# A change to a kernel

A Trainium2 kernel in raw Bass. Each change is traced through the code before it is run; then its result is given, and at the end why.

## The inputs

From the reference program:

~~~python
kernel_name = 'mk_hybrid_d1_jaxref_r4_33d7ad'
~~~

The reference program's inputs, by name, type and shape:

~~~text
L0_attn_a_x: float32 [8, 1024, 256]
L0_attn_a_wq: float32 [256, 256]
L0_attn_a_bq: float32 [256]
L0_attn_a_wk: float32 [256, 256]
L0_attn_a_bk: float32 [256]
L0_attn_a_wv: float32 [256, 256]
L0_attn_a_bv: float32 [256]
L0_attn_a_wo: float32 [256, 256]
L0_attn_a_bo: float32 [256]
L0_attn_a_w3d: float32 [3, 256]
L0_attn_a_b3d: float32 [3]
L0_attn_b_Wkqv: float32 [16, 256, 48]
L0_attn_b_bkqv: float32 [16, 48]
L0_ffn_W_r: float32 [256, 256]
L0_ffn_W_k: float32 [256, 256]
L0_ffn_W_v: float32 [256, 256]
L0_ffn_mu_r: float32 [256]
L0_ffn_mu_k: float32 [256]
~~~

## The kernel

This version passes the check below. Parts that the changes do not touch are left out, as marked.

~~~python
from contextlib import ExitStack
import concourse.bass as bass
from concourse import mybir
F32 = mybir.dt.float32
BF16 = mybir.dt.bfloat16
ALU = mybir.AluOpType
ACT = mybir.ActivationFunctionType
AX = mybir.AxisListType
P = 128
B, S, C = 8, 1024, 256
H, HD = 16, 16
NT = S // P
NC = C // P
HALF = S // 2
TPH = HALF // P
GH = 4
NG = H // GH
# ... lines 18 to 23 left out
VC = C + 4
POS, ONE = C, C + 3
VW = HD + 1
# ... lines 27 to 34 left out
KEY_PIECES = [(kt, P * kt, HALF) for kt in range(TPH)] + \
             [(kt, max(HALF, P * kt), S) for kt in range(NT)]
DIAGONAL = [q0 == P * kt for kt, q0, _ in KEY_PIECES]
NTH_DIAGONAL = [sum(DIAGONAL[:m]) for m in range(len(KEY_PIECES))]
QUERY_PIECES = [(i, 0, P * (i + 1)) for i in range(TPH)] + \
               [(i, 0, HALF) for i in range(TPH, NT)] + \
               [(i, HALF, P * (i + 1)) for i in range(TPH, NT)]
NP = len(KEY_PIECES)
assert NP == len(QUERY_PIECES) == 12
NS = NG * NP
LEAD = NP + 2
PIECES = B * NS
SLOTS = PIECES + LEAD + 4
GROUPS = B * NG
X_BUFFERS = 3
# ... lines 50 to 107 stand in the diff
        for key, first, count, step, after in stage_jobs(s, n, h):
            delay[key] = after
            parts += [(start + first + step * k, key, k, k == count - 1) for k in range(count)]
    parts.sort(key=lambda part: part[0])
    rows = [(4 * NP * (g + 1) + 1, ("maxima", g)) for g in range(GROUPS)]
# ... lines 113 to 132 stand in the diff
                    free[bank[key]] = NEVER
# ... lines 134 to 152 stand in the diff
P1_COLS = sum(S - P * j for j in range(NT))
def bass_hybrid(nc, x, wq, bq, wk, bk, wv, bv, wo, bo, w3d, b3d, wkqv, bkqv, w_r, w_k, w_v,
                mu_r, mu_k, out):
    parts_dram = nc.dram_tensor("parts_dram", [B, 2, NHT, 3, HD, H8, S], BF16, kind="Internal").ap()
    nc.disable_value_cache = True
    with ExitStack() as ctx:
        def sb(name, shape, dt=F32):
            return ctx.enter_context(nc.sbuf_tensor(name, shape, dt))
        def psum(name):
            return ctx.enter_context(nc.psum_tensor(name, [P, HALF], F32))
        def sem(name):
            return ctx.enter_context(nc.semaphore(name))
# ... lines 165 to 167 left out
        o_bank = psum("o_bank")
        ident = sb("ident", [P, P])
        identb = sb("identb", [P, P], BF16)
        mask = sb("mask", [P, HALF])
        wvp = sb("wvp", [P, NC, C + 3])
        bias_vp = sb("bias_vp", [P, C + 3])
        wrT = sb("wrT", [P, NC, C])
        wkT = sb("wkT", [P, NC, C])
        wvT = sb("wvT", [P, NC, C])
        wkq = sb("wkq", [P, NC, 2, NHT, HD, H8])
        wv3 = sb("wv3", [P, NC, H, HD])
        bv3 = sb("bv3", [P, H, HD])
        cols = sb("cols", [P, 10])
        BV, MUR, MUK, BKQ = 0, 2, 4, 6
        xs = [sb(f"xs{k}", [P, NT, C]) for k in range(X_BUFFERS)]
        xh = sb("xh", [P, TPH, C])
        xt = sb("xt", [P, NC, XO + S])
        st = sb("st", [P, 2, TPH, 6])
        mv = sb("mv", [P, 2, TPH, 2])
        var_eps = sb("var_eps", [P, 2, TPH])
        rstd = sb("rstd", [P, 2, TPH])
        minus_half = sb("minus_half", [P, TPH])
        vp = sb("vp", [P, NT, VC])
        neg_pos = sb("neg_pos", [P, NT, 3])
        pb = sb("pb", [P, 3, S])
# ... lines 193 to 204 stand in the diff
        piece_max = sb("piece_max", [P, GH, NP])
# ... lines 206 to 225 stand in the diff
        setup_full, setup_taken = sem("setup_full"), sem("setup_taken")
        x_loaded = [[sem(f"x_loaded{k}{h}") for h in range(2)] for k in range(X_BUFFERS)]
        out_stored = [sem(f"out_stored{h}") for h in range(2)]
        ln_step, rstd_ready, xh_ready, tr_full, xt_ready = (
            sem(n) for n in ("ln_step", "rstd_ready", "xh_ready", "tr_full", "xt_ready"))
        v1_full, vp_ready, neg_ready, pb_full, pb_ready = (
            sem(n) for n in ("v1_full", "vp_ready", "neg_ready", "pb_full", "pb_ready"))
        sq_ready, sum_ready, dist2_ready, log_done, dist_done, p1_exp, p1_sel, pv1_full, rinv_done, x1_done = (
            sem(n) for n in ("sq_ready", "sum_ready", "dist2_ready", "log_done", "dist_done", "p1_exp", "p1_sel",
                             "pv1_full", "rinv_done", "x1_done"))
        (diff_done, xr_ready, xk_ready, k_full, r_full, kr_ready, ka_ready, rexp_done, rlog_done,
         th_ready, v_full, tm_ready, x_added) = (
            sem(n) for n in (
                "diff_done", "xr_ready", "xk_ready", "k_full", "r_full", "kr_ready", "ka_ready",
                "rexp_done", "rlog_done", "th_ready", "v_full", "tm_ready", "x_added"))
        kq_full, x32_ready, hi_done, rest_done, mid_done, lo_done, v3_full, v3_ready = (
            sem(n) for n in ("kq_full", "x32_ready", "hi_done", "rest_done", "mid_done", "lo_done",
                             "v3_full", "v3_ready"))
        part_stored = [sem(f"part_stored{k}") for k in range(2)]
        stack_ready = [sem(f"stack_ready{r}") for r in range(STACKS)]
        max_full, max_free, c_step, negmax_ready, negmaxT_full, negmaxT_ready, crow_ready = (
            sem(n) for n in ("max_full", "max_free", "c_step", "negmax_ready", "negmaxT_full",
                             "negmaxT_ready", "crow_ready"))
        s_full, exp_done, sel_done, pv_done, ot_ready, on_full, rsum_done, on_ready, xb_added = (
            sem(n) for n in ("s_full", "exp_done", "sel_done", "pv_done", "ot_ready",
# ... lines 251 to 256 stand in the diff
        x_tok = x.rearrange("b (t p) c -> b p t c", p=P)
        out_tok = out.rearrange("b (t p) c -> b p t c", p=P)
        def dve_statistics(at, s, n, h):
            dve, q = nc.vector, LN_AT[s, n, h]
            r, src = q % 2, xs[n % X_BUFFERS]
            base = 3 * q
            for t in range(TPH):
                yield at(t)
                if s == "att1":
                    if t == 0:
                        dve.wait_ge(x_loaded[n % X_BUFFERS][h], 16 * (n // X_BUFFERS + 1))
                elif s == "ffn2":
                    dve.wait_ge(x1_done, 8 * n + TPH * h + t + 1)
                elif s == "proj3":
                    dve.wait_ge(x_added, 2 * FFN_AT["ffn2", n, h] + t // 2 + 1)
                elif t == 0:
                    dve.wait_ge(xb_added, 8 * n + 2 * (NG - 1) + h + 1)
                last = dve.bn_stats(st[:, r, t, :], src[:, TPH * h + t, :])
            last.then_inc(ln_step, 1)
            yield at(TPH)
            if q >= 2:
                dve.wait_ge(xh_ready, TPH * (q - 1))
            dve.wait_ge(ln_step, base + 1).then_inc(stats_seen, 1)
            for t in range(TPH):
                last = dve.bn_aggr(mv[:, r, t, :], st[:, r, t, :])
# ... lines 282 to 293 stand in the diff
            for t in range(TPH):
                yield at(7 + t)
                pool.tensor_scalar(xh[:, t, :], src[:, TPH * h + t, :], mv[:, r, t, 0:1], rstd[:, r, t:t + 1],
# ... lines 297 to 315 stand in the diff
                yield PARTS_AT["tr", s, n, h, c][0]
                nc.tensor.wait_ge(xh_ready, TPH * (q + 1))
                bank = side_job(("tr", s, n, h, c), xt_ready, 2 * q + c + 1)
                for t in range(TPH):
                    mm = nc.tensor.transpose(bank[:, P * t:P * (t + 1)], xh[:, t, P * c:P * (c + 1)],
                                             ident[:, :])
                mm.then_inc(tr_full, 1)
        def dve_values1(n):
            dve = nc.vector
            for t in range(NT):
                yield EMPTIED_AT["values1", "att1", n, 0, t]
                dve.wait_ge(v1_full, 8 * n + t + 1)
                dve.tensor_tensor(vp[:, t, 0:C + 3], side_of("values1", "att1", n, 0, t)[:, 0:C + 3], bias_vp[:, :],
                                  ALU.add).then_inc(vp_ready, 1)
                if t % TPH == TPH - 1:
                    h = t // TPH
                    yield EMPTIED_AT["values1", "att1", n, 0, t]
                    dve.wait_ge(vp_ready, 8 * n + t + 1)
                    if n > 0:
                        dve.wait_ge(p1_exp, NP * n)
                    dve.tensor_scalar(neg_pos[:, TPH * h:TPH * (h + 1), :],
                                      vp[:, TPH * h:TPH * (h + 1), POS:POS + 3], -1.0, None,
                                      ALU.mult).then_inc(neg_ready, 1)
        def dve_distances(at, n):
            dve = nc.vector
            for p in range(NP):
                kt, q0, q1 = KEY_PIECES[p]
                w = q1 - q0
# ... lines 344 to 346 left out
                dve.scalar_tensor_tensor(out=sq[:, p % 2, 0, 0:w], in0=sq[:, p % 2, 0, 0:w],
                                         scalar=TINY, in1=sq[:, p % 2, 2, 0:w],
                                         op0=ALU.max, op1=ALU.add).then_inc(dist2_ready, 1)
        def dve_residuals(n):
            dve = nc.vector
            for t in range(NT):
                yield EMPTIED_AT["attend", "att1", n, 0, t]
                bank = side_of("attend", "att1", n, 0, t)
                dve.wait_ge(pv1_full, 8 * n + t + 1)
# ... lines 356 to 358 left out
                dve.scalar_tensor_tensor(out=res, in0=bank[:, 0:C], scalar=rinv1[:, t:t + 1], in1=res,
                                         op0=ALU.mult, op1=ALU.add).then_inc(x1_done, 1)
        def act_positions(n):
            for k in range(6):
                h, c = divmod(k, 3)
                yield EMPTIED_AT["positions", "att1", n, 0, k]
                nc.scalar.wait_ge(pb_full, 6 * n + k + 1)
                nc.scalar.activation(pb[:, c, HALF * h:HALF * (h + 1)], side_of("positions", "att1", n, 0, k)[:, :],
                                     ACT.Copy).then_inc(pb_ready, 1)
        def act_distances(at, n):
            act = nc.scalar
            def square(p, c):
                kt, q0, q1 = KEY_PIECES[p]
                w = q1 - q0
                if c == 0:
# ... lines 374 to 381 stand in the diff
                    mm.then_inc(sq_ready, 1)
                if c == 2:
                    mm.then_inc(third_ready, 1)
            def transform(p, k):
                kt, q0, q1 = KEY_PIECES[p]
                w = q1 - q0
                d = sq[:, p % 2, 0, 0:w]
                at = P1_AT[kt] + q0 - P * kt
                if k == 0:
                    act.wait_ge(dist2_ready, NP * n + p + 1)
                    act.activation(d, d, ACT.Ln).then_inc(log_done, 1)
                elif k == 1:
                    act.wait_ge(log_done, NP * n + p + 1)
                    act.activation(d, d, ACT.Exp, scale=0.5).then_inc(dist_done, 1)
# ... lines 396 to 401 stand in the diff
                for k in range(3):
                    if p < NP:
                        yield at(PIECE_AT[p] + PIECE_TIME[p] * 2 * k // 6)
                        square(p, k)
                    if p > 0:
                        yield at(PIECE_AT[p] + PIECE_TIME[p] * (2 * k + 1) // 6)
                        transform(p - 1, k)
        def pool_att1(at, n):
            pool = nc.gpsimd
            def select(p):
                kt, q0, _ = KEY_PIECES[p]
                block = p1[:, P1_AT[kt]:P1_AT[kt] + P]
                pool.wait_ge(p1_exp, NP * n + p + 1).then_inc(p1_seen, 1)
                pool.affine_select(out=block, in_=block, compare_op=ALU.is_ge, fill=0.0, base=0,
                                   pattern=[[1, P]], channel_multiplier=-1).then_inc(p1_sel, 1)
            for p in range(NP + 2):
# ... lines 418 to 420 left out
                if p < NP:
                    yield at(PIECE_AT[p] + PIECE_TIME[p] * 3 // 6)
                    w = KEY_PIECES[p][2] - KEY_PIECES[p][1]
                    pool.wait_ge(sq_ready, NP * n + p + 1)
                    pool.tensor_tensor(sq[:, p % 2, 0, 0:w], sq[:, p % 2, 0, 0:w],
                                       sq[:, p % 2, 1, 0:w], ALU.add).then_inc(sum_ready, 1)
        def pe_values1(n):
            pe = nc.tensor
            for t in range(NT):
                job = "values1", "att1", n, 0, t
                yield PARTS_AT[job][0]
                if t % TPH == 0:
                    pe.wait_ge(xt_ready, 2 * LN_AT["att1", n, t // TPH] + 2)
                bank = side_job(job, vp_ready, 8 * n + t + 1)
                for c in range(NC):
                    mm = pe.matmul(bank[:, 0:C + 3], xt[:, c, XO + P * t:XO + P * (t + 1)], wvp[:, c, :],
                                   start=(c == 0), stop=(c == NC - 1))
                mm.then_inc(v1_full, 1)
        def pe_positions(n):
            pe = nc.tensor
            for k in range(6):
                h, c = divmod(k, 3)
                job = "positions", "att1", n, 0, k
# ... lines 444 to 446 left out
                for t in range(TPH):
                    mm = pe.transpose(bank[:, P * t:P * (t + 1)],
                                      vp[:, TPH * h + t, POS + c:POS + c + 1].to_broadcast([P, P]),
                                      ident[:, :])
                mm.then_inc(pb_full, 1)
        def pe_attend(n):
            pe = nc.tensor
            for t in range(NT):
                job = "attend", "att1", n, 0, t
                yield PARTS_AT[job][0]
                m = t + 1 if t < TPH else TPH + t + 1
                pe.wait_ge(p1_exp, NP * n + m)
                pe.wait_ge(p1_sel, NT * n + t + 1)
                bank = side_job(job, x1_done, 8 * n + t + 1)
                for kt in range(t + 1):
                    yield PARTS_AT[job][kt // 2]
                    at = P1_AT[kt] + P * (t - kt)
                    mm = pe.matmul(bank[:, 0:VC], p1[:, at:at + P], vp[:, kt, :],
                                   start=(kt == 0), stop=(kt == t))
                mm.then_inc(pv1_full, 1)
        def pool_ffn(at, s, n, h):
            pool, f, src = nc.gpsimd, FFN_AT[s, n, h], xs[n % X_BUFFERS]
# ... lines 469 to 493 stand in the diff
            for c in range(NC):
                yield at(19 + 2 * c)
                if f > 0:
                    dve.wait_ge(k_full, 2 * f)
                dve.wait_ge(diff_done, 2 * f + c + 1)
                last = dve.scalar_tensor_tensor(
                    out=xk[:, c, :], in0=xr[:, c, :], scalar=cols[:, MUK + c:MUK + c + 1],
                    in1=before[:, c, :], op0=ALU.mult, op1=ALU.add)
# ... lines 502 to 519 stand in the diff
            act, f = nc.scalar, FFN_AT[s, n, h]
# ... lines 521 to 534 stand in the diff
                elif k == 1:
                    act.wait_ge(rexp_done, job)
                    act.activation(r, r, ACT.Ln, bias=1.0).then_inc(rlog_done, 1)
                else:
                    act.wait_ge(rlog_done, job)
                    act.activation(r, r, ACT.Exp, scale=-1.0).then_inc(th_ready, 1)
            for j in range(2):
                yield EMPTIED_AT["keys", s, n, h, j]
                relu_k(j)
            for j, k, late in ((0, 0, 0), (0, 1, 1), (1, 0, 0), (0, 2, 3), (1, 1, 2), (1, 2, 4)):
                yield EMPTIED_AT["receptance", s, n, h, j] + late
                sigmoid(j, k)
        def pe_ffn(s, n, h):
            pe, f = nc.tensor, FFN_AT[s, n, h]
            for j in range(2):
                job = "keys", s, n, h, j
                yield PARTS_AT[job][0]
                pe.wait_ge(xk_ready, f + 1)
                bank = side_job(job, kr_ready, 2 * f + j + 1)
                for c in range(NC):
                    yield PARTS_AT[job][c]
                    mm = pe.matmul(bank[:, :], wkT[:, c, P * j:P * (j + 1)], xk[:, c, :],
                                   start=(c == 0), stop=(c == NC - 1))
                mm.then_inc(k_full, 1)
            for name, lhs, rhs, full, taken, ready, value in (
                    ("receptance", xr, wrT, r_full, rexp_done, xr_ready, f + 1),
                    ("products", ka, wvT, v_full, tm_ready, ka_ready, 2 * f + 2)):
                for j in range(2):
# ... lines 563 to 566 left out
                    for t in range(2):
                        yield PARTS_AT[job][t]
                        for c in range(NC):
                            mm = pe.matmul(bank[:, C * t:C * (t + 1)],
                                           lhs[:, c, P * (2 * j + t):P * (2 * j + t + 1)], rhs[:, c, :],
                                           start=(c == 0), stop=(c == NC - 1))
                    mm.then_inc(full, 1)
        def dve_proj3(at, n):
# ... lines 575 to 589 stand in the diff
            act = nc.scalar
            for j in range(8):
# ... lines 592 to 609 stand in the diff
                    parts_dram[n, kq, ht].rearrange("r d h n -> (d h) r n")[:, :, HALF * h:HALF * (h + 1)],
                    parts[:, j % 2, :, :]).then_inc(part_stored[j % 2], 16)
            for group in range(NG * n, NG * n + (1 if n else STACKS)):
                sp_stack(group)
        def pe_proj3(n):
            pe = nc.tensor
            for j in range(8):
                h, kq, ht = j // 4, (j // NHT) % 2, j % NHT
                job = "project", "proj3", n, 0, j
                yield PARTS_AT[job][0]
                pe.wait_ge(xt_ready, 2 * LN_AT["proj3", n, h] + 2)
                bank = side_job(job, x32_ready, 8 * n + j + 1)
                for c in range(NC):
                    yield PARTS_AT[job][c]
                    mm = pe.matmul(bank[:, :], wkq[:, c, kq, ht, :, :],
                                   xt[:, c, XO + HALF * h:XO + HALF * (h + 1)],
                                   start=(c == 0), stop=(c == NC - 1))
                mm.then_inc(kq_full, 1)
        def pe_values3(n):
            for j in range(4):
                job = "values3", "proj3", n, 0, j
                yield PARTS_AT[job][0]
                bank = side_job(job, v3_ready, 4 * n + j + 1)
                for t in range(2):
                    yield PARTS_AT[job][t]
                    at = P * (2 * j + t)
                    for c in range(NC):
                        mm = nc.tensor.matmul(bank[:, C * t:C * (t + 1)], xt[:, c, XO + at:XO + at + P],
                                              wv3[:, c, :, :], start=(c == 0), stop=(c == NC - 1))
                mm.then_inc(v3_full, 1)
        def dve_values3(at, n):
            for j in range(4):
# ... lines 642 to 645 left out
                for t in range(2):
                    last = nc.vector.tensor_tensor(
# ... lines 648 to 650 left out
                last.then_inc(v3_ready, 1)
# ... lines 652 to 656 left out
        def sp_store(n, h):
            nc.sync.wait_ge(x_added, 2 * FFN_AT["ffn4", n, h] + 2)
            nc.sync.dma_start(out_tok[n][:, TPH * h:TPH * (h + 1), :],
                              xs[n % X_BUFFERS][:, TPH * h:TPH * (h + 1), :]).then_inc(out_stored[h], 16)
        def sp_stack(group):
# ... lines 662 to 664 left out
            if group >= STACKS:
                nc.sync.wait_ge(s_full, GH * NP * (group - STACKS + 1))
            for k in range(2):
                nc.sync.wait_ge(part_stored[k], 64 * n + 64)
            src = parts_dram[n]
# ... lines 670 to 679 left out
        emptied = [None, None, None]
        def side_of(*job):
            return side[BANK[job]]
        def side_job(job, taken, value):
            k = BANK[job]
            if emptied[k] is not None:
                nc.tensor.wait_ge(*emptied[k])
            emptied[k] = (taken, value)
            return side[k]
        def pe_att3(u):
# ... lines 690 to 692 left out
            if 0 <= t < PIECES:
# ... lines 694 to 696 left out
                tile, k0, k1 = QUERY_PIECES[m]
# ... lines 698 to 700 left out
                pe.matmul(max_bank[u % MAX_BANKS][:, 0:k1 - k0], qs[r][0:KROWS, j, P * tile:P * (tile + 1)],
                          ks[r][0:KROWS, j, k0:k1], start=True, stop=True).then_inc(max_full, 1)
            if 0 <= e < PIECES:
# ... lines 704 to 706 left out
                kt, q0, q1 = KEY_PIECES[m]
# ... lines 708 to 711 left out
                pe.matmul(exp_bank[k % EXP_BANKS][:, 0:q1 - q0], ks[r][:, j, P * kt:P * (kt + 1)],
                          qs[r][:, j, q0:q1], start=True, stop=True).then_inc(s_full, 1)
            if j == GH - 1 and 1 <= e <= PIECES:
                g, m = divmod(e - 1, NP)
                n = g // NG
                kt, q0, q1 = KEY_PIECES[m]
# ... lines 718 to 720 left out
                pe.wait_ge(exp_done, GH * e)
                if DIAGONAL[m]:
                    pe.wait_ge(sel_done, NT * g + NTH_DIAGONAL[m] + 1)
                if kt == 0:
                    pe.wait_ge(ot_ready, 2 * g + h)
                for j in range(GH):
                    mm = pe.matmul(o_bank[32 * j:32 * j + VW, q0 - HALF * h:q1 - HALF * h],
                                   v3[n % 2][:, kt, GH * (g % NG) + j, :], pt[:, (e - 1) % 2, j, 0:q1 - q0],
                                   start=(kt == 0), stop=(q1 - q0 == P), skip_group_check=True)
                mm.then_inc(pv_done, 1)
        def act_att3(u):
# ... lines 732 to 734 left out
            if 0 <= e < PIECES:
                m = e % NP
                kt, q0, q1 = KEY_PIECES[m]
# ... lines 738 to 743 left out
        def dve_att3(u):
            dve = nc.vector
            t, j = divmod(u, GH)
            if 0 <= t < PIECES:
                g, m = divmod(t, NP)
                tile, k0, k1 = QUERY_PIECES[m]
# ... lines 750 to 759 left out
                if m == NP - 1 and j == GH - 1:
# ... lines 761 to 764 left out
                    dve.tensor_scalar(neg_max[:, 0, :, :], piece_max[:, :, 0:NT], -1.0, None,
                                      ALU.mult).then_inc(c_step, 1)
                    dve.wait_ge(c_step, 2 * g + 2)
                    dve.scalar_tensor_tensor(out=neg_max[:, 1, :, :], in0=piece_max[:, :, 0:NT],
                                             scalar=-1.0, in1=neg_max[:, 0, :, :], op0=ALU.mult,
                                             op1=ALU.subtract).then_inc(negmax_ready, 1)
        def pool_att3(u):
# ... lines 772 to 774 left out
            if j == 0 and 0 <= e < PIECES and DIAGONAL[e % NP]:
                block = pt[:, e % 2, :, 0:P]
                pool.wait_ge(exp_done, GH * (e + 1)).then_inc(exp_seen, 1)
                pool.affine_select(out=block, in_=block, compare_op=ALU.is_ge, fill=0.0, base=0,
                                   pattern=[[0, GH], [1, P]], channel_multiplier=-1).then_inc(sel_done, 1)
        def sp_att3(u):
# ... lines 781 to 785 left out
            if j == 0 and late == 35 and 0 <= n < B - 2:
                for h in range(2):
                    sp_store(n, h)
                for h in range(2):
                    if n + X_BUFFERS < B:
                        sp_load(n + X_BUFFERS, h)
        def pe_maxima(g):
# ... lines 793 to 795 left out
            for c in range(2):
                mm = nc.tensor.transpose(bank[0:GH * NT, P * c:P * (c + 1)],
                                         neg_max[:, c, :, :].rearrange("p j t -> p (j t)"), identb[:, :])
            mm.then_inc(negmaxT_full, 1)
        def dve_maxima(g):
            yield EMPTIED_AT["maxima", g]
# ... lines 802 to 804 left out
            bank = side_of("maxima", g)[:, :].bitcast(BF16)
            nc.vector.tensor_copy(neg_maxT[:, :, :],
                                  bank[0:GH * NT, 0:2 * P].rearrange("p (c n) -> p c n", c=2)
                                  ).then_inc(negmaxT_ready, 1)
        def sp_maxima(g):
            yield EMPTIED_AT["maxima", g] + 1
            r = g % STACKS
            nc.sync.wait_ge(negmaxT_ready, g + 1)
            for c in range(2):
                nc.sync.dma_start(qs[r][KROWS + c:KROWS + c + 1, :, :], neg_maxT[:, c, :]
                                  ).then_inc(crow_ready, 16)
# ... lines 816 to 830 stand in the diff
            dve, k = nc.vector, 2 * g + h
            dve.wait_ge(on_full, k + 1)
            o = side_of("output", g, h)[:, :].rearrange("p (t j d) -> p t j d", t=TPH, j=GH)
            if k > 0:
                dve.wait_ge(on_ready, k)
            dve.reciprocal(rsum[:, :, :], o[:, :, :, HD]).then_inc(rsum_done, 1)
# ... lines 837 to 839 left out
            dve.tensor_tensor(on[:, :, :, :], o[:, :, :, 0:HD],
                              rsum[:, :, :].unsqueeze(3).to_broadcast([P, TPH, GH, HD]),
                              ALU.mult).then_inc(on_ready, 1)
        def pool_output(g, h):
            yield EMPTIED_AT["output", g, h] + 2
            n, c0 = g // NG, GH * HD * (g % NG)
            nc.gpsimd.wait_ge(on_ready, 2 * g + h + 1)
            nc.gpsimd.wait_ge(x_added, 2 * FFN_AT["ffn2", n, h] + 2)
            x_half = xs[n % X_BUFFERS][:, TPH * h:TPH * (h + 1), c0:c0 + GH * HD]
            nc.gpsimd.tensor_tensor(x_half, x_half, on[:, :, :, :].rearrange("p t j d -> p t (j d)"),
                                    ALU.add).then_inc(xb_added, 1)
        def schedule(attention, maxima, output, stage):
            parts = [maxima(g) for g in range(GROUPS) if maxima]
            parts += [output(g, h) for g in range(GROUPS) for h in range(2) if output]
            parts += [part for start, s, n, h in STAGES for part in stage(clock(start), s, n, h)]
# ... lines 855 to 864 stand in the diff
        def _(sp):
            for k, w in enumerate((wv, wo, w_r, w_k, w_v)):
                sp.dma_start(raw[:, k, :, :], w.rearrange("(a p) c -> p a c", p=P)).then_inc(raw_loaded, 16)
            sp.dma_start(raw3d, w3d).then_inc(raw_loaded, 16)
            for a in range(NC):
                sp.dma_start(raw_kqv[:, a, :, :],
# ... lines 871 to 873 left out
            sp.dma_start(rows[:, 3 * C:3 * C + H * 48],
                         bkqv.rearrange("(a h) f -> a (h f)", a=1)).then_inc(rows_loaded, 16)
            sp.dma_start(bo_all, bo.rearrange("(a n) -> a n", a=1).to_broadcast([P, C])).then_inc(rows_loaded, 16)
            sp.dma_start(bias_vp[:, C:C + 3],
# ... lines 878 to 883 left out
            schedule(sp_att3, sp_maxima, None, lambda at, s, n, h: [sp_proj3(at, n)] if s == "proj3" and h == 0 else [])
            for n in range(B - 2, B):
                for h in range(2):
                    sp_store(n, h)
            for h in range(2):
                sp.wait_ge(out_stored[h], 16 * B)
        @block.gpsimd
        def _(pool):
            for m in (ident, identb, mask):
# ... lines 893 to 901 left out
            pool.memset(xt[:, :, XO - 1:XO], 0.0).then_inc(consts_ready, 1)
# ... lines 903 to 915 left out
        def _(act):
# ... lines 917 to 923 left out
        def _(dve):
# ... lines 925 to 939 left out
            for dst in (wvp, wrT, wkT, wvT):
                for a in range(NC):
                    dve.wait_ge(setup_full, job + 1)
                    dve.tensor_copy(dst[:, a, 0:C], side[job % 2][:, 0:C]).then_inc(setup_taken, 1)
# ... lines 944 to 947 left out
            dve.memset(bv_wide, 1.0).then_inc(bv_spread, 1)
            dve.wait_ge(setup_taken, job)
            dve.wait_ge(bv_spread, 1)
            for a in range(NC):
                dve.tensor_scalar(bv_wide[:, a, :], bv_wide[:, a, :], cols[:, BV + a:BV + a + 1], None,
                                  ALU.mult).then_inc(bv_spread, 1)
# ... lines 954 to 959 left out
            dve.tensor_tensor(bias_vp[:, 0:C], side[job % 2][:, 0:C], bo_all, ALU.add).then_inc(setup_taken, 1)
            job += 1
            dve.wait_ge(setup_full, job + 2)
            for a in range(NC):
                dve.tensor_copy(wvp[:, a, 0:C], side[job % 2][:, 0:C]).then_inc(setup_taken, 1)
# ... lines 965 to 973 left out
        def _(pe):
# ... lines 975 to 982 left out
            for k in (1, 2, 3, 4):
                for c in range(NC):
                    bank = setup_job()
                    for a in range(NC):
                        mm = pe.transpose(bank[:, P * a:P * (a + 1)], raw[:, k, a, P * c:P * (c + 1)], ident[:, :])
                    mm.then_inc(setup_full, 1)
# ... lines 989 to 991 left out
            for k, piece in enumerate(pieces):
                mm = pe.matmul(bank[:, k:k + 1], piece, ident[0:1, 0:1], start=True, stop=True)
            mm.then_inc(setup_full, 1)
            bank = setup_job()
            for a in range(NC):
                mm = pe.transpose(bank[:, 3 * a:3 * (a + 1)], raw3d[:, P * a:P * (a + 1)], ident[0:3, 0:3])
            mm.then_inc(setup_full, 1)
            pe.wait_ge(bv_spread, 3)
            bank = setup_job()
            for a in range(NC):
                mm = pe.matmul(bank[:, 0:C], bv_wide[:, a, :], wvp[:, a, 0:C], start=(a == 0), stop=(a == NC - 1))
            mm.then_inc(setup_full, 1)
            for c in range(NC):
                bank = setup_job()
                for a in range(NC):
                    mm = pe.matmul(bank[:, 0:C], raw[:, 0, a, P * c:P * (c + 1)], wvp[:, a, 0:C],
                                   start=(a == 0), stop=(a == NC - 1))
                mm.then_inc(setup_full, 1)
# ... lines 1010 to 1021 left out
def kernel(**inputs):
# ... lines 1023 to 1028 left out
    for name in _INS:
        a = _np.ascontiguousarray(inputs[name])
        arrays[f"in_{name}_dram"] = a
        args.append(nc.dram_tensor(f"in_{name}_dram", a.shape, _mybir.dt.from_np(a.dtype), kind="ExternalInput").ap())
    for i, (shape, dtype) in enumerate(_OUTS):
        dt = _mybir.dt.from_np(_np.dtype(dtype))
        args.append(nc.dram_tensor(f"out_{i}_dram", shape, dt, kind="ExternalOutput").ap())
# ... lines 1036 to 1038 left out
~~~

## The check

Each version is built for the chip and then run in the instruction-level simulator with its race detector on. The run must end, and the outputs must be finite and agree with the reference within bounds. A version can fail by a data race, a semaphore race, a deadlock, NaN or inf, wrong values, a read of memory that it has not written, or a refusal by the build. The simulator fills memory that was never written with NaN and refuses most reads of bytes that still belong to an earlier tile.

## Change 1, to the kernel above

~~~diff
--- before.py
+++ after.py
@@ -50,58 +50,45 @@
 XO = 16
 QUARTERS = 4 * SLOTS
 TURN = 4 * NS
-ATT1, FFN2, FFN4, PROJ3 = -46, 35, 75, 112
-FIRST = {("att1", 0): -240, ("ffn2", 0): -154, ("proj3", 0): -88,
-         ("att1", 1): -36, ("ffn2", 1): 50, ("proj3", 1): 112}
+STARTS = {("att1", 0): -36, ("att1", 1): -24, ("ffn4", 0): 38, ("ffn2", 0): 56, ("ffn4", 1): 74, ("ffn2", 1): 92,
+          ("proj3", 0): 108, ("proj3", 1): 138}
+HEAD = -200
 OUTPUT_AT = [4 * (LEAD + TPH + 1) + 1, 4 * (LEAD + NP + 1) + 1]
-LN_HALF = {"att1": 12, "ffn2": 20, "ffn4": 20, "proj3": 10}
 STAGES = []
-for n in range(B + 2):
-    if n < B:
-        STAGES += [(FIRST.get((s, n), TURN * (n - 1) + at), s, n, 0)
-                   for s, at in (("att1", ATT1), ("ffn2", FFN2), ("proj3", PROJ3))]
-    if 2 <= n <= B:
-        STAGES += [(TURN * (n - 1) + FFN4, "ffn4", n - 2, 0)]
-STAGES += [(start + LN_HALF[s], s, n, 1) for start, s, n, _ in STAGES]
+for n in range(B + 1):
+    for (s, h), at in STARTS.items():
+        if s == "ffn4" and n >= 2:
+            STAGES.append((TURN * (n - 1) + at, s, n - 2, h))
+        elif s != "ffn4" and n < B:
+            STAGES.append((TURN * (n - 1) + at if n else HEAD + at, s, n, h))
 STAGES += [(OUTPUT_AT[h] + 4 * NP * (GROUPS - 1) + 10, "ffn4", B - 1, h) for h in range(2)]
 STAGES.sort()
 LN_AT = {stage[1:]: q for q, stage in enumerate(STAGES)}
 FFN_AT = {key: f for f, key in enumerate([stage[1:] for stage in STAGES if stage[1] in ("ffn2", "ffn4")])}
+EDGE_AT = {key[:2]: k for k, key in enumerate([key for key in FFN_AT if key[2] == 0])}
 def halves_before(stage, n, h):
     return sum(1 for item in STAGES[:LN_AT[stage, n, h]] if item[1] in ("ffn2", "ffn4"))
-PIECE_TIME = [max(3, 1 + 5 * (q1 - q0) // HALF) for _, q0, q1 in KEY_PIECES] + [5, 5, 5]
+PIECE_TIME = [{P: 4, 2 * P: 5, 3 * P: 7, 4 * P: 8}[q1 - q0] for _, q0, q1 in KEY_PIECES] + [5, 5, 5]
 PIECE_AT = [32 + sum(PIECE_TIME[:p]) for p in range(NP + 4)]
 def attended_from(t):
     return t + 2 if t < TPH else TPH + t + 2
+PROJECT_AT = [18, 22, 26, 30, 46, 49, 52, 55]
+VALUES_AT = [34, 37, 57, 59]
 JOBS = {"ln": [("tr", c, 12 + c, 1, 1, 2) for c in range(NC)],
         "att1": [("values1", t, 16 + 2 * t + TPH * (t // TPH), 1, 1, 2) for t in range(NT)] +
-                [("positions", k, 26 + k + 7 * (k // 3), 1, 1, 1) for k in range(6)] +
+                [("positions", k, 25 + k + 9 * (k // 3), 1, 1, 1) for k in range(6)] +
                 [("attend", t, PIECE_AT[attended_from(t)] + 2, t // 2 + 1, 1, 2) for t in range(NT)],
-        "ffn": [("keys", j, 24 + 3 * j, 2, 1, 1) for j in range(2)] +
-               [("receptance", j, 30 + 4 * j, 2, 1, 1) for j in range(2)] +
-               [("products", j, 37 + 3 * j, 2, 1, 2) for j in range(2)],
-        "proj3": [("project", j, 24 + 4 * j, 2, 1, 1) for j in range(8)] +
-                 [("values3", j, 26 + 4 * j, 2, 1, 2) for j in range(4)]}
+        "ffn": [("keys", j, 24 + 2 * j, 2, 1, 1) for j in range(2)] +
+               [("receptance", j, 32 + 2 * j, 2, 1, 1) for j in range(2)] +
+               [("products", j, 37 + 2 * j, 2, 1, 2) for j in range(2)],
+        "proj3": [("project", j, PROJECT_AT[j], 2, 1, 1) for j in range(8)] +
+                 [("values3", j, VALUES_AT[j], 2, 1, 2) for j in range(4)]}
 def stage_jobs(s, n, h):
     jobs = [((name, s, n, h, k), *when) for name, k, *when in JOBS["ln"]]
     body = "ffn" if s in ("ffn2", "ffn4") else s
     if body == "ffn" or h == 0:
         jobs += [((name, s, n, h, k), *when) for name, k, *when in JOBS[body]]
     return jobs
-def attention_time(u):
-    t, j = divmod(u, GH)
-    width = [k1 - k0 for _, k0, k1 in QUERY_PIECES][t % NP] + [q1 - q0 for _, q0, q1 in KEY_PIECES][(t - LEAD) % NP]
-    return width + (4 * ([q1 - q0 for _, q0, q1 in KEY_PIECES][(t - LEAD - 1) % NP] + 64) if j == GH - 1 else 0)
-LEFT = [max(2700 - attention_time(u), 300) for u in range(GH * NP)]
-TICK = [0]
-for u in range(QUARTERS + 200):
-    TICK.append(TICK[-1] + LEFT[u % (GH * NP)] * GH * NP / sum(LEFT))
-def moment(tick):
-    if tick < 0:
-        return tick
-    u = next(u for u, at in enumerate(TICK) if at >= tick - 1e-6)
-    first = next(k for k in range(tick, -2, -1) if k < 0 or u > 0 and TICK[u - 1] >= k - 1e-6)
-    return u + (tick - first - 1) / 8
 def place():
     parts, delay = [], {}
     for start, s, n, h in STAGES:
@@ -113,20 +100,19 @@
     rows += [(OUTPUT_AT[h] + 4 * NP * g + 5, ("output", g, h)) for g in range(GROUPS) for h in range(2)]
     rows.sort()
     quarters, bank, emptied, late = {}, {}, {}, []
-    free, before, shift, tick = [BEGIN, BEGIN, BEGIN], BEGIN, 0, BEGIN
+    free, before, shift, u = [BEGIN, BEGIN, BEGIN], BEGIN, 0, BEGIN
     while parts or rows:
-        u = moment(tick)
-        while rows and rows[0][0] <= u and min(free) <= tick:
+        while rows and rows[0][0] <= u and min(free) <= u:
             key = rows.pop(0)[1]
             k = free.index(min(free))
-            quarters[key], bank[key], emptied[key] = [u], k, moment(tick + 2)
-            free[k] = tick + 2
+            quarters[key], bank[key], emptied[key] = [u], k, u + 2
+            free[k] = u + 2
         if parts:
             at, key, k, last = parts[0]
             regained = max(0, shift - max(0, at - before) // 4)
-            if at + regained <= tick and (k > 0 or min(free) <= tick):
+            if at + regained <= u and (k > 0 or min(free) <= u):
                 parts.pop(0)
-                before, shift = at, max(regained, tick - at)
+                before, shift = at, max(regained, u - at)
                 late.append((at, shift))
                 if k == 0:
                     bank[key] = free.index(min(free))
@@ -134,19 +120,18 @@
                     quarters[key] = []
                 quarters[key].append(u)
                 if last:
-                    free[bank[key]] = tick + delay[key]
-                    emptied[key] = moment(tick + delay[key])
-        tick += 1
+                    emptied[key] = free[bank[key]] = u + delay[key]
+        u += 1
     return quarters, bank, emptied, late
 NEVER = 10 ** 6
 BEGIN = STAGES[0][0]
 PARTS_AT, BANK, EMPTIED_AT, LATE = place()
 BANK[0,], BANK[1,] = 0, 1
-END = int(max(EMPTIED_AT.values())) + 20
+END = max(EMPTIED_AT.values()) + 20
 WRITTEN_AT = {}
 for k in range(BEGIN, END):
     since, shift = ([(BEGIN, 0)] + [entry for entry in LATE if entry[0] <= k])[-1]
-    WRITTEN_AT[k] = max(moment(k + max(0, shift - (k - since) // 4)), WRITTEN_AT.get(k - 1, BEGIN))
+    WRITTEN_AT[k] = max(k + max(0, shift - (k - since) // 4), WRITTEN_AT.get(k - 1, BEGIN))
 def clock(start):
     return lambda k: WRITTEN_AT[start + k]
 P1_AT = [sum(S - P * j for j in range(kt)) for kt in range(NT)]
@@ -193,12 +178,11 @@
         sq = sb("sq", [P, 2, 3, HALF])
         p1 = sb("p1", [P, P1_COLS])
         rinv1 = sb("rinv1", [P, NT])
-        xr, xk, ka = (pb[:, k, :].rearrange("p (c n) -> p c n", c=NC) for k in range(3))
-        kr = sq[:, 0, 0:2, :]
-        th = sq[:, 1, 0:2, :].rearrange("p a (b c) -> p (a b) c", c=C)
-        tm = sb("tm", [P, TPH, C])
-        x32 = sb("x32", [P, 2, HALF])
-        parts = sb("parts", [P, 2, 3, HALF], BF16)
+        xk, xr, ka = (sb(name, [P, NC, HALF]) for name in ("xk", "xr", "ka"))
+        th = sb("th", [P, TPH, C])
+        edge = sb("edge", [P, 2, NC, 1])
+        x32 = p1[:, 0:2 * HALF].rearrange("p (r n) -> p r n", r=2)
+        parts = p1[:, 2 * HALF:5 * HALF].bitcast(BF16).rearrange("p (r k n) -> p r k n", r=2, k=3)
         v3 = [sb(f"v3{k}", [P, NT, H, VW]) for k in range(2)]
         ks = [sb(f"ks{r}", [SROWS, GH, S], BF16) for r in range(STACKS)]
         qs = [sb(f"qs{r}", [SROWS, GH, S], BF16) for r in range(STACKS)]
@@ -206,20 +190,20 @@
         neg_max = sb("neg_max", [P, 2, GH, NT], BF16)
         neg_maxT = sb("neg_maxT", [GH * NT, 2, P], BF16)
         pt = sb("pt", [P, 2, GH, HALF])
-        ot = sb("ot", [P, 2, HALF])
+        ot = sb("ot", [P, HALF])
         rsum = sb("rsum", [P, TPH, GH])
         on = sb("on", [P, TPH, GH, HD])
         raw = pt[:, :, :, :].rearrange("p a b n -> p (a b n)")[:, 0:5 * NC * C].rearrange(
             "p (w a n) -> p w a n", w=5, a=NC)
-        raw3d = ot[0:3, 0, 0:C]
+        raw3d = ot[0:3, 0:C]
         raw_kqv = p1[:, 0:NC * H * 48].rearrange("p (a h f) -> p a h f", a=NC, h=H)
         rows = sq[0:1, :, :, :].rearrange("p a b n -> p (a b n)")
         bv_row, mur_row, muk_row = (rows[:, k * C:(k + 1) * C] for k in range(3))
         kqv_row = rows[:, 3 * C:3 * C + H * 48].rearrange("p (t h f) -> p t h f", t=NHT, h=H8)
         bkq_row = rows[:, 3 * C + H * 48:3 * C + H * 48 + 2 * C].rearrange(
             "p (q t d h) -> p q t d h", q=2, t=NHT, d=HD)
-        bo_all = tm[:, 0, :]
-        bv_wide = tm[:, 1, :].rearrange("p (a n) -> p a n", a=NC)
+        bo_all = th[:, 0, :]
+        bv_wide = th[:, 1, :].rearrange("p (a n) -> p a n", a=NC)
         raw_loaded, rows_loaded, cleared, consts_ready, rows_ready, bv_spread, weights_ready = (
             sem(n) for n in ("raw_loaded", "rows_loaded", "cleared", "consts_ready", "rows_ready",
                              "bv_spread", "weights_ready"))
@@ -251,6 +235,7 @@
                              "on_full", "rsum_done", "on_ready", "xb_added"))
         o_full = [sem(f"o_full{h}") for h in range(2)]
         third_ready = sem("third_ready")
+        edge_kept, edge_put = sem("edge_kept"), sem("edge_put")
         rows_of_ones = sem("rows_of_ones")
         stats_seen, p1_seen, exp_seen, scores_seen = (
             sem(name) for name in ("stats_seen", "p1_seen", "exp_seen", "scores_seen"))
@@ -282,12 +267,24 @@
             last.then_inc(ln_step, 1)
             dve.wait_ge(ln_step, base + 2)
             dve.tensor_scalar(var_eps[:, r, :], mv[:, r, :, 1], EPS, None, ALU.add).then_inc(ln_step, 1)
+            if n > 0:
+                return
+            for t in range(TPH):
+                yield at(7 + t)
+                if t == 0:
+                    dve.wait_ge(rstd_ready, q + 1)
+                    if q > 0:
+                        dve.wait_ge(tr_full, 2 * q)
+                dve.tensor_scalar(xh[:, t, :], src[:, TPH * h + t, :], mv[:, r, t, 0:1], rstd[:, r, t:t + 1],
+                                  ALU.subtract, ALU.mult).then_inc(xh_ready, 1)
         def pool_normalise(at, s, n, h):
             pool, q = nc.gpsimd, LN_AT[s, n, h]
             r, src = q % 2, xs[n % X_BUFFERS]
             yield at(6)
             pool.wait_ge(ln_step, 3 * q + 3)
             pool.tensor_tensor(rstd[:, r, :], var_eps[:, r, :], minus_half[:, :], ALU.pow).then_inc(rstd_ready, 1)
+            if n == 0:
+                return
             pool.wait_ge(rstd_ready, q + 1)
             if q > 0:
                 pool.wait_ge(tr_full, 2 * q)
@@ -297,19 +294,28 @@
                                    ALU.subtract, ALU.mult).then_inc(xh_ready, 1)
         def act_transposed(at, s, n, h):
             act, q = nc.scalar, LN_AT[s, n, h]
+            last = xt[:, :, XO + HALF - 1:XO + HALF]
+            kept = edge[:, 0 if s == "ffn2" else 1, :, :]
             for c in range(NC):
                 yield EMPTIED_AT["tr", s, n, h, c]
                 act.wait_ge(tr_full, 2 * q + c + 1)
                 if c == 0:
                     if s == "att1":
                         act.wait_ge(v3_full, 4 * n)
-                    else:
-                        act.wait_ge(v1_full, 8 * (n + 1 if s == "ffn2" else min(n + 3, B)) if s != "proj3" else 0)
+                        act.wait_ge(kq_full, 8 * n)
+                    elif s != "proj3":
+                        act.wait_ge(v1_full, 8 * (n + 1 if s == "ffn2" else min(n + 3, B)))
                     if halves_before(s, n, h):
                         act.wait_ge(xr_ready, halves_before(s, n, h))
+                    if h == 1 and s in ("ffn2", "ffn4"):
+                        act.wait_ge(edge_kept, EDGE_AT[s, n] + 1)
+                        act.activation(last, kept, ACT.Copy).then_inc(edge_put, 1)
                 act.activation(xt[:, c, XO + HALF * h:XO + HALF * (h + 1)],
                                side_of("tr", s, n, h, c)[:, :],
                                ACT.Copy).then_inc(xt_ready, 1)
+            if h == 0 and s in ("ffn2", "ffn4"):
+                act.wait_ge(xt_ready, 2 * q + 2)
+                act.activation(kept, last, ACT.Copy).then_inc(edge_kept, 1)
         def pe_transposed(s, n, h):
             q = LN_AT[s, n, h]
             for c in range(NC):
@@ -374,8 +380,6 @@
                     act.wait_ge(neg_ready, 2 * n + kt // TPH + 1)
                     act.wait_ge(pb_ready, 6 * n + (3 if q1 <= HALF else 6))
                     act.wait_ge(p1_exp, NP * n + max(0, p - 1))
-                    if p == 0 and halves_before("att1", n, 0):
-                        act.wait_ge(tm_ready, 2 * halves_before("att1", n, 0))
                 mm = act.activation(sq[:, p % 2, c, 0:w], pb[:, c, q0:q1], ACT.Square,
                                     bias=neg_pos[:, kt, c:c + 1])
                 if c == 1:
@@ -396,6 +400,8 @@
                 else:
                     if p == 0:
                         act.wait_ge(pv1_full, 8 * n)
+                        for r in range(2):
+                            act.wait_ge(part_stored[r], 64 * n)
                     act.wait_ge(dist_done, NP * n + p + 1)
                     act.activation(p1[:, at:at + w], d, ACT.Exp, scale=-SCALE).then_inc(p1_exp, 1)
             for p in range(NP + 1):
@@ -469,25 +475,23 @@
             for c in range(NC):
                 yield at(16 + c)
                 if c == 0:
-                    if s == "ffn2":
-                        pool.wait_ge(p1_exp, NP * (n + 1))
                     if f > 0:
                         pool.wait_ge(r_full, 2 * f)
+                    if h == 1:
+                        pool.wait_ge(edge_put, EDGE_AT[s, n] + 1)
                 pool.wait_ge(xt_ready, 2 * LN_AT[s, n, h] + c + 1)
                 pool.tensor_tensor(xr[:, c, :], xt[:, c, XO + HALF * h:XO + HALF * (h + 1)],
                                    xt[:, c, XO - 1 + HALF * h:XO - 1 + HALF * (h + 1)],
                                    ALU.subtract).then_inc(diff_done, 1)
             for j in range(2):
-                yield at(28 + 3 * j)
+                yield at(28 + 2 * j)
                 pool.wait_ge(kr_ready, 2 * f + j + 1)
-                if f > 0:
-                    pool.wait_ge(v_full, 2 * f)
-                pool.tensor_tensor(ka[:, j, :], kr[:, j, :], kr[:, j, :], ALU.mult).then_inc(ka_ready, 1)
+                pool.tensor_tensor(ka[:, j, :], ka[:, j, :], ka[:, j, :], ALU.mult).then_inc(ka_ready, 1)
             for j in range(2):
-                yield at(42 + 3 * j)
+                yield at(42 + 2 * j)
                 pool.wait_ge(tm_ready, 2 * f + j + 1)
                 pair = src[:, TPH * h + 2 * j:TPH * h + 2 * j + 2, :]
-                pool.tensor_tensor(pair, pair, tm[:, 2 * j:2 * j + 2, :], ALU.add).then_inc(x_added, 1)
+                pool.tensor_tensor(pair, pair, th[:, 2 * j:2 * j + 2, :], ALU.add).then_inc(x_added, 1)
         def dve_ffn(at, s, n, h):
             dve, f = nc.vector, FFN_AT[s, n, h]
             before = xt[:, :, XO - 1 + HALF * h:XO - 1 + HALF * h + HALF]
@@ -502,18 +506,16 @@
             last.then_inc(xk_ready, 1)
             dve.wait_ge(xk_ready, f + 1)
             for c in range(NC):
-                yield at(25 + 2 * c)
+                yield at(23 + 2 * c)
                 last = dve.scalar_tensor_tensor(
                     out=xr[:, c, :], in0=xr[:, c, :], scalar=cols[:, MUR + c:MUR + c + 1],
                     in1=before[:, c, :], op0=ALU.mult, op1=ALU.add)
             last.then_inc(xr_ready, 1)
             for j in range(2):
                 yield EMPTIED_AT["products", s, n, h, j]
-                if f > 0:
-                    dve.wait_ge(x_added, 2 * f - 1 + j)
                 dve.wait_ge(th_ready, 2 * f + j + 1)
                 dve.wait_ge(v_full, 2 * f + j + 1)
-                dve.tensor_tensor(tm[:, 2 * j:2 * j + 2, :], th[:, 2 * j:2 * j + 2, :],
+                dve.tensor_tensor(th[:, 2 * j:2 * j + 2, :], th[:, 2 * j:2 * j + 2, :],
                                   side_of("products", s, n, h, j)[:, :].rearrange("p (t c) -> p t c", c=C),
                                   ALU.mult).then_inc(tm_ready, 1)
         def act_ffn(at, s, n, h):
@@ -521,14 +523,14 @@
             def relu_k(j):
                 act.wait_ge(k_full, 2 * f + j + 1)
                 if f > 0:
-                    act.wait_ge(ka_ready, 2 * f - 1 + j)
-                act.activation(kr[:, j, :], side_of("keys", s, n, h, j)[:, :], ACT.Relu).then_inc(kr_ready, 1)
+                    act.wait_ge(v_full, 2 * f)
+                act.activation(ka[:, j, :], side_of("keys", s, n, h, j)[:, :], ACT.Relu).then_inc(kr_ready, 1)
             def sigmoid(j, k):
                 job = 2 * f + j + 1
                 r = th[:, 2 * j:2 * j + 2, :]
                 if k == 0:
                     if f > 0:
-                        act.wait_ge(tm_ready, 2 * f - 1 + j)
+                        act.wait_ge(x_added, 2 * f - 1 + j)
                     act.wait_ge(r_full, job)
                     act.activation(r, side_of("receptance", s, n, h, j)[:, :].rearrange("p (t c) -> p t c", c=C),
                                    ACT.Exp, scale=-1.0).then_inc(rexp_done, 1)
@@ -575,15 +577,15 @@
             dve = nc.vector
             for j in range(8):
                 r = j % 2
-                yield at(24 + 4 * j + 3)
+                yield at(PROJECT_AT[j] + 3)
                 dve.wait_ge(part_stored[r], 64 * n + 16 * (j // 2))
                 dve.wait_ge(x32_ready, 8 * n + j + 1)
                 dve.tensor_copy(parts[:, r, HI, :], x32[:, r, :]).then_inc(hi_done, 1)
-                yield at(24 + 4 * j + 4)
+                yield at(PROJECT_AT[j] + 4)
                 dve.wait_ge(hi_done, 8 * n + j + 1)
                 dve.tensor_tensor(x32[:, r, :], x32[:, r, :], parts[:, r, HI, :],
                                   ALU.subtract).then_inc(rest_done, 1)
-                yield at(24 + 4 * j + 5)
+                yield at(PROJECT_AT[j] + 5)
                 dve.wait_ge(rest_done, 8 * n + j + 1)
                 dve.tensor_copy(parts[:, r, MID, :], x32[:, r, :]).then_inc(mid_done, 1)
         def act_proj3(at, n):
@@ -592,18 +594,20 @@
                 yield EMPTIED_AT["project", "proj3", n, 0, j]
                 kq, ht = (j // NHT) % 2, j % NHT
                 act.wait_ge(kq_full, 8 * n + j + 1)
+                if j == 0:
+                    act.wait_ge(pv1_full, 8 * (n + 1))
                 act.wait_ge(lo_done, 8 * n + max(j - 1, 0))
                 act.activation(x32[:, j % 2, :], side_of("project", "proj3", n, 0, j)[:, :], ACT.Identity,
                                bias=cols[:, BKQ + 2 * kq + ht:BKQ + 2 * kq + ht + 1]).then_inc(x32_ready, 1)
         def pool_proj3(at, n):
             for j in range(8):
-                yield at(24 + 4 * j + 6)
+                yield at(PROJECT_AT[j] + 6)
                 nc.gpsimd.wait_ge(mid_done, 8 * n + j + 1)
                 nc.gpsimd.tensor_tensor(parts[:, j % 2, LO, :], x32[:, j % 2, :], parts[:, j % 2, MID, :],
                                         ALU.subtract).then_inc(lo_done, 1)
         def sp_proj3(at, n):
             for j in range(8):
-                yield at(24 + 4 * j + 7)
+                yield at(PROJECT_AT[j] + 7)
                 h, kq, ht = j // 4, (j // NHT) % 2, j % NHT
                 nc.sync.wait_ge(lo_done, 8 * n + j + 1)
                 nc.sync.dma_start(
@@ -816,15 +820,15 @@
         def act_output(g, h):
             yield OUTPUT_AT[h] + 4 * NP * g
             nc.scalar.wait_ge(pv_done, NP * g + (TPH if h == 0 else NP))
-            if 2 * g + h > 1:
-                nc.scalar.wait_ge(on_full, 2 * g + h - 1)
-            nc.scalar.activation(ot[:, h, :], o_bank[:, :], ACT.Copy).then_inc(ot_ready, 1)
+            if 2 * g + h > 0:
+                nc.scalar.wait_ge(on_full, 2 * g + h)
+            nc.scalar.activation(ot[:, :], o_bank[:, :], ACT.Copy).then_inc(ot_ready, 1)
         def pe_output(g, h):
             yield PARTS_AT["output", g, h][0]
             nc.tensor.wait_ge(ot_ready, 2 * g + h + 1)
             bank = side_job(("output", g, h), on_ready, 2 * g + h + 1)
             for q in range(TPH):
-                mm = nc.tensor.transpose(bank[:, P * q:P * (q + 1)], ot[:, h, P * q:P * (q + 1)], ident[:, :])
+                mm = nc.tensor.transpose(bank[:, P * q:P * (q + 1)], ot[:, P * q:P * (q + 1)], ident[:, :])
             mm.then_inc(on_full, 1)
         def dve_output(g, h):
             yield EMPTIED_AT["output", g, h]
@@ -855,10 +859,10 @@
             parts = [[next(part), part] for part in parts]
             for u in range(BEGIN, END):
                 attention(u)
-                while parts and (first := min(parts, key=lambda entry: entry[0]))[0] < u + 1:
-                    first[0] = max(first[0], next(first[1], NEVER))
-                    if first[0] == NEVER:
-                        parts.remove(first)
+                for entry in parts:
+                    while entry[0] <= u:
+                        entry[0] = next(entry[1], NEVER)
+                parts = [entry for entry in parts if entry[0] < NEVER]
             assert not parts
         block = ctx.enter_context(nc.Block())
         @block.sync
~~~

### Trace

1. Hunks in order.
   - Constants: new STARTS/HEAD/EDGE_AT, retimed JOBS and PIECE_TIME, and `moment`/`TICK` removed. This touches the issue order on every queue and the side-bank choice.
   - `place`, `END`, `WRITTEN_AT`: integer quarters.
   - Buffers: `xk`, `xr`, `ka`, `th`, `edge` become their own tensors. `kr` and `tm` go. `x32` and `parts` become views of `p1`, `ot` loses one slot, and `bo_all`/`bv_wide` move into `th`.
   - Two semaphores: `edge_kept`, `edge_put`.
   - Layer norm: DVE writes `xh` for n = 0, Pool otherwise.
   - `act_transposed`: saves and restores one `xt` column, and waits on `kq_full`.
   - `act_distances`: drops `tm_ready`, adds `part_stored`.
   - FFN: `ka` squared in place, `th` multiplied in place.
   - proj3: new times and a `pv1_full` wait. Output: single `ot`. `schedule`: list order inside a quarter.

2. Stage order. TURN = 4·4·12 = 192. Batch 0 starts at -236, -224, -144, -108, -92, -62, so q = 0..5. A middle turn gives att1 -36 and -24, ffn4 h0 38, ffn2 h0 56, ffn4 h1 74, ffn2 h1 92, proj3 108 and 138, next att1 156. The last ffn4 starts at 1575 and 1607. Piece times 8,7,5,4,8,8,8,8,8,7,5,4 sum to 80. The last attend runs at parts 119..122, which is 83..86 in a turn, before ffn2 h1 at 92.

3. Can `xh_ready`, now incremented by two engines, be met by the wrong increments? DVE does the stages with n = 0 (q = 0..5 and ffn4 of batch 0) and Pool the rest. Each first executes `wait_ge(tr_full, 2 * q)`. That count means PE has transposed q-1, after its own `xh_ready` wait of TPH·q. Increments of q therefore start only when all earlier ones are in. On DVE, `rstd_ready` q+1 covers the Pool power and `ln_step` base+2 covers `mv`. Closed.

4. The saved column. ffn4 h0 and ffn2 h0 both overwrite the first half of `xt` before either h1 runs, and h1 needs column XO+HALF-1. After h0, ACT waits `xt_ready` 2q+2 and copies `last` into `kept`. Before h1 it waits `edge_kept` EDGE_AT+1 and copies back, after `xr_ready` of every earlier half. Pool waits `edge_put` before reading, and DVE's `before` read follows Pool's `diff_done`. The h0 order and h1 order agree (ffn4 then ffn2), so the EDGE_AT counts match. Slots 0 and 1 separate the two bodies. Reuse of a slot follows Pool, then `xr_ready`, then ACT. `edge` is written before it is read, and the views are [P, 2, 1] fp32 on both sides.

5. Does the next h0 write to `xt` outrun the `kept` read? Both are on ACT, and the write does not wait on `edge_kept`. The Trainium skill says ScalarE's queue is strict FIFO, so a later ACT increment covers the earlier ACT work. Here ffn2 h0's write waits for `tr_full`, many instructions later, and before those transposes PE has waited `exp_done` of ACT exps issued after the `kept` read, which cover that read. No stale value arises.

6. Other readers of `xt`. att1 now waits `v3_full` 4n and `kq_full` 8n: all proj3 reads of earlier batches. Those PE jobs lie at 108+55 and 108+59 = 167, before att1's transposes at 168 (equal times keep stage order), so ACT never waits on something PE has behind it. ffn waits `v1_full`; proj3 follows through `xr_ready`. values3 j = 2 at 57 comes after project j = 4 at 46, which waits for h1.

7. `p1` sharing. `p1` has 4608 columns; `x32` takes 1024 and `parts` 1536 fp32, which is 3072 bf16 = 2·3·512. The first `x32` write waits `pv1_full` 8(n+1), so every attend has read. Each attend had waited for its exps and selects. DVE and Pool write `parts` only after `x32_ready`. The next batch's first exp waits `part_stored[r]` 64n: four stores of 16 per slot per batch. The Trainium skill warns that two DMAs in flight on one semaphore make counts ambiguous. Here `part_stored[r]` 16·(j//2) is waited before the slot is refilled, so one is in flight per semaphore.

8. proj3 pace. For j = 4..7, ACT empties at 48, 51, 54, 57; DVE works at 49..51, 52..54, 55..57; Pool at 52, 55. `x32` j = 6 waits `lo_done` of j = 4, at Pool 52. SP's store of j = 4 at 53 precedes DVE's wait at 55. No inversion.

9. `ka` in place. Relu waits `v_full` 2f, so the last product matmuls have read. Pool squares after `kr_ready` 2f+j+1, and PE waits `ka_ready` 2f+2. ffn4's products at 75..78 precede ffn2's keys at 80, so the relu's wait is behind issued work. The removed Pool `v_full` wait is replaced by relu's.

10. `th` in place. Sigmoid waits `x_added` 2f-1+j, exactly Pool's add j of f-1. DVE waits `th_ready` and `v_full`; Pool waits `tm_ready`. The setup rows in `th` are read by DVE and PE; the first sigmoid needs `r_full`, which PE issues after its setup matmuls and after DVE's `xr_ready`. `sq` and `pb` no longer alias FFN data, so the dropped `tm_ready` and `p1_exp` waits go with the removed aliases.

11. Single `ot`: copy k waits `on_full` k, so the k-1 transposes have read it. Copies are 32 and 16 quarters apart; transposes follow 5 later unless a side bank is late.

12. Tight point: ffn4 h0's statistics at 38 wait `xb_added` of the last output h0. That output copies at 29, transposes at 34, empties at 36, and Pool adds at 38. DVE would hang if `dve_output` were issued after 38. Around 34 the neighbours are attend t = 3 at 30,31 (free at 33) and nothing else until maxima at 49, so a bank is free. `schedule` lists outputs before stages. proj3 h1 statistics at 138 follow ffn2 h1's multiply at 134 and add at 136; a common slip moves both, since WRITTEN_AT[138] loses none of the shift. Closed by these times.

13. Store reuse: `late == 35` is about quarter 140, and the new ffn4 h1 ends at 118. The lines fixing `late` are left out, but `sp_store` itself waits `x_added`.

14. Space: added 3·4096 + 4096 + 16 = 16400 bytes; removed 4096 + 4096 + 6144 + 2048 = 16384. Growth is 16 bytes. The views keep their dtypes and engines; no new GpSimd operand is in PSUM. Left-out lines could still name `tm` or `kr`; none printed does.

15. Weighing: no certain fault was found. The riskiest new access is `x32`/`parts` over `p1`, closed by `act.wait_ge(pv1_full, 8 * (n + 1))` and `act.wait_ge(part_stored[r], 64 * n)`. The remaining doubt is an order inversion in the retimed queues, near step 12. The forecast is a pass.

Verdict before the run: it passes the check (chance of passing: 85 in 100).

### Result

The version deadlocked.

~~~text
DeadlockException: Deadlock detected!
simulate(): machine quiescent with 10 timeline(s) still parked — deadlock:
  Core 0: SP waits for DVE, DVE waits for PE, PE waits for SP.
  Core 0: SP is stuck at I-494 (DMACopy, kernel.py:818): negmaxT_ready (Sem168) is 19 and must be >= 20. DVE I-13351 (TensorCopy, kernel.py:810) would add 1, but comes 18 instructions after I-13332, where DVE is stuck; 12 more instructions would add to it.
  Core 0: DVE is stuck at I-13332 (EventSemaphore, just before kernel.py:760): max_full (Sem163) is 960 and must be >= 961. PE I-23188 (Matmult, kernel.py:705) would add 1, but comes 1 instruction after I-23187, where PE is stuck; 575 more instructions would add to it.
  Core 0: PE is stuck at I-23187 (EventSemaphore, just before kernel.py:705): stack_ready2 (Sem162) is 864 and must be >= 1008. SP I-501 (DMACopy, kernel.py:675) would add 16, but comes 4 instructions after I-494, where SP is stuck; 35 more instructions would add to it.
  Core 0: ACT is stuck at I-6754 (Activation, kernel.py:746): s_full (Sem170) is 904 and must be >= 905. PE I-23190 (Matmult, kernel.py:716) would add 1, but comes 2 instructions after I-23187
~~~

## Trying a fix

SP is in `sp_maxima(19)`. DVE and PE have finished 960 = 48·20 maxima matmuls and start group 20; PE likely waits there for its stack. `sp_proj3` issues `sp_stack(20)` after store 7, nominally 768 + 108 + 55 + 7 = 938. `sp_maxima(19)` is at 961 + 2 + 1 = 964 and is listed first on a tie. So a slip of 26 inverts them.

The retimed STARTS and JOBS put 34 parts into quarters 68 to 91 (+10), four more collisions at 126 to 131, and one each at 168 and 181. `// 4` floors every gap, so gaps of 2 or 3 regain nothing: 16 gained, 12 regained per turn. Batches 2 to 5 reach 170 with slips 14, 18, 22, 26.

The slip must be worked off each turn. Moving only the stack would leave the drift growing; `// 3` in both formulas keeps the new times.

~~~diff
--- before.py
+++ after.py
@@ -110,5 +110,5 @@
         if parts:
             at, key, k, last = parts[0]
-            regained = max(0, shift - max(0, at - before) // 4)
+            regained = max(0, shift - max(0, at - before) // 3)
             if at + regained <= u and (k > 0 or min(free) <= u):
                 parts.pop(0)
@@ -132,5 +132,5 @@
 for k in range(BEGIN, END):
     since, shift = ([(BEGIN, 0)] + [entry for entry in LATE if entry[0] <= k])[-1]
-    WRITTEN_AT[k] = max(k + max(0, shift - (k - since) // 4), WRITTEN_AT.get(k - 1, BEGIN))
+    WRITTEN_AT[k] = max(k + max(0, shift - (k - since) // 3), WRITTEN_AT.get(k - 1, BEGIN))
 def clock(start):
     return lambda k: WRITTEN_AT[start + k]
~~~

With gaps of 3 regaining one quarter, the slip is about 9 at 170 and 0 by 50 of the next turn, so the stack goes out near 179, before 192, in every turn. The risk is the tighter clock against `u + delay`: positions at 37 tie with the values emptied at 36, and the ffn4 statistics at 38 tie with the Pool add. List order appears to settle both. Left-out yields and late bank waits keep some doubt. Chance of passing: 80 in 100.

The patched version passed the check.

The run confirms that faster regain in both formulas ends the cycle; neither hunk was run alone, the slips of 14 to 26 are hand counts that no run printed, and the patched version was not run on a chip. It cures the fault by issue order: no wait is added, and the new times stay. It gives up slack between `clock` and `u + delay`. "PE likely waits there" rested on left-out lines; the message bears it out.

## Why change 1 failed

Each queue issues in order, so a load must be issued ahead of any instruction on its queue that waits, through other engines, on that load. No semaphore enforces this; the row times, `attention(u)` and `clock` set it. Before the change, the older spacing and the `TICK` map likely kept the slip under the margin. A chip would hang too: the Trainium skill's hang page names unsatisfiable semaphore waits.

The trace in hindsight. Step 1 listed `place`, but no later step ran it. Step 8 checked proj3 at nominal times and stopped at its stores, never following `sp_stack(group)` against `sp_maxima`, so its "No inversion" is false for SP. Step 12 met the slip but weighed it only between two stages, where "a common slip moves both" holds, and closed its row times at nominal quarters. Rows do not share that slip: `rows` is served at its own times once a bank is free, ahead of parts, and `attention(u)` runs at fixed quarters, while `clock` moves stage work late.

The nominal margin of 26 quarters is the same in every turn, so one turn looked safe. Following `place` from turn to turn shows that part of the slip is carried over. The waits traced in steps 3 to 7 and 9 to 11 do not bear on this cycle.

To carry over. When a change retimes a static issue schedule, run its placement loop over all turns, or until the slip stops growing. Then compare the slipped issue time of each instruction that others wait for, here a load, with that of any instruction on the same queue that waits for it through other engines.
